# A change to a kernel

A Trainium2 kernel in raw Bass. Each change is traced through the code before it is run; then its result is given, and at the end why.

## The inputs

From the reference program:

~~~python
kernel_name = 'mk_prb_d1_jaxref_r8_33c943'
~~~

The reference program's inputs, by name, type and shape:

~~~text
L0_attn_hidden_states: float32 [16, 512, 128]
L0_attn_Wq: float32 [128, 128]
L0_attn_bq: float32 [128]
L0_attn_Wk: float32 [32, 128]
L0_attn_bk: float32 [32]
L0_attn_Wv: float32 [32, 128]
L0_attn_bv: float32 [32]
L0_attn_Wo: float32 [128, 128]
L0_attn_bo: float32 [128]
L0_ffn_w_gate: float32 [352, 128]
L0_ffn_w_up: float32 [352, 128]
L0_ffn_w_down: float32 [128, 352]
~~~

## The kernel

This version passes the check below. Parts that the changes do not touch are left out, as marked.

~~~python
import concourse.bass as bass
from concourse import mybir
from contextlib import ExitStack
F32 = mybir.dt.float32
BF16 = mybir.dt.bfloat16
U32 = mybir.dt.uint32
ALU = mybir.AluOpType
ACT = mybir.ActivationFunctionType
AX = mybir.AxisListType
P = 128
NB, S, D = 16, 512, 128
H, KV = 16, 4
HD = D // H
GH = H // KV
TT = S // P
FF = 352
FCH = [(0, 128), (128, 128), (256, 96)]
QB = 16
NPROD = 9
KC = NPROD * HD
KM = KC + 3
SLOTS = H * TT // 2
TILES = H * TT
NS = 4
NP = 16
SCALE = 1.0 / float(HD) ** 0.5
EPS = 1e-5
MAGIC = float(1 << 22)
SIXTH = 1.0 / 6.0
SIXTH_HIGH = SIXTH * (1.0 + 2.0 ** -22)
TINY = 1e-12
EXPO, HALF = 0x7F800000, 0x00400000
UNITS = {1: ("xqT", 0, 0), 2: ("gate", 0, 0), 3: ("up", 0, 0), 4: ("xnT", 2, 0),
         5: ("gate", 0, 1), 6: ("up", 0, 1), 7: ("mT", 0, 3), 8: ("q", 2, 0), 9: ("qrot", 2, 0),
         10: ("gate", 0, 2), 11: ("up", 0, 2), 12: ("k", 2, 0), 13: ("v", 2, 0),
         14: ("gate", 0, 3), 15: ("up", 0, 3), 20: ("out", -1, 0), 23: ("mT", 1, 0),
         25: ("mT", 1, 1), 28: ("hT", 0, 0), 29: ("hT", 0, 1), 30: ("hT", 0, 2), 31: ("mT", 1, 2)}
STAGE = {"mT": "B", "xnT": "A", "q": "A", "qrot": "A", "k": "A", "v": "A", "xqT": "F",
         "gate": "F", "up": "F", "hT": "F", "out": "O"}
PER = {"mT": KV, "xnT": 1, "q": 1, "qrot": 1, "k": 1, "v": 1, "xqT": 1, "gate": TT, "up": TT,
       "hT": 3, "out": 1}
def stages(i):
    return ("A" * (i + 2 < NB) + "B" * (0 <= i + 1 < NB) + "C" * (0 <= i < NB)
            + "F" * (0 <= i < NB) + "O" * (0 <= i - 1 < NB))
def units(i, st):
    out = {}
    for n, (kind, db, k) in UNITS.items():
        on = STAGE[kind] in st
        if kind == "mT" and db == 0:
            on = "C" in st
        if on:
            out[n] = (kind, i + db, k)
    return out
# ... lines 54 to 57 left out
def block_kernel(nc, x, wqT, wqrT, wkkT, wvT, woT, bq2, bk2, bv_rows, bo_rows, ctx_rows, w_ffn,
                 rope_q, rope_k, eye, q_scr, k_scr, d_scr, out):
    ctx = ExitStack()
    with ctx:
        def sb(name, shape, dt=F32):
            return ctx.enter_context(nc.sbuf_tensor(name, shape, dt))
        def ps(name, shape):
            return ctx.enter_context(nc.psum_tensor(name, shape, F32))
        def sem(name):
            return ctx.enter_context(nc.semaphore(name))
        x_all = sb("x_all", [P, NB * TT, D])
        mv_all = sb("mv_all", [P, NB * TT, 2])
        std_all = sb("std_all", [P, NB * TT])
        rstd_all = sb("rstd_all", [P, NB * TT])
        eps = sb("eps", [P, 1])
        ident = sb("ident", [P, P])
# ... lines 74 to 77 left out
        wo = sb("wo", [P, D])
# ... lines 79 to 84 left out
        WC = 6 * P + FF
        wst = sb("wst", [P, 4, WC // QB])
        wgT = sb("wgT", [P, FF])
        wuT = sb("wuT", [P, FF])
        wdT = sb("wdT", [P, 3, D])
        xnA = sb("xnA", [P, TT, D])
        xnT = sb("xnT", [P, S])
        qc = sb("qc", [P, S])
        qs = sb("qs", [P, S])
# ... lines 94 to 98 left out
        vstage = sb("vstage", [P, TT, 32])
        Q = sb("Q", [KM, 2, H, S], BF16)
        K = sb("K", [KM, 2, KV, S], BF16)
        V = sb("V", [P, 2, TT, KV, 32])
        negm = sb("negm", [P, KV, GH * TT])
# ... lines 104 to 111 left out
        craw = sb("craw", [P, 2, S])
        cm = sb("cm", [P, 2, S])
        rows = sb("rows", [P, 2])
        dsum = sb("dsum", [P, 64])
        drec = sb("drec", [P, 64])
        rep = sb("rep", [P, S])
        ctxn = sb("ctxn", [P, S])
        xnF = sb("xnF", [P, S])
        xmag = sb("xmag", [P, S])
        xst = sb("xst", [P, 4, S // QB])
        xqT = sb("xqT", [P, S])
# ... lines 123 to 125 left out
        up = sb("up", [P, 2, FF])
        hh = sb("hh", [P, TT, FF])
        hmag = sb("hmag", [P, TT, FF])
        hst = sb("hst", [P, 4, TT * FF // QB])
        hT = sb("hT", [P, 3, S])
        xb = sb("xb", [P, TT, D])
        ob = sb("ob", [P, S])
        scT = ps("scT", [P, 2, S])
        sc = ps("sc", [P, NS, S])
        cps = ps("cps", [P, S])
        misc = ps("misc", [P, S])
        misc_b = misc[:, :].bitcast(BF16)
        ready = {k: sem(f"{k}_ready") for k in PER}
        taken = {k: sem(f"{k}_taken") for k in PER}
# ... lines 140 to 152 left out
        s_pv = sem("pv_done")
        s_sc = sem("scores_ready")
        s_max = sem("max_done")
        s_ctx = sem("context_copied")
        s_xnA = sem("xnA_ready")
        s_u = sem("gated_done")
        s_qadd0 = sem("q_sum_done")
        s_ones = sem("ones_set")
# ... lines 161 to 171 left out
        s_vp = sem("v_placed")
# ... lines 173 to 176 left out
        s_drec = sem("denominators_inverted")
        s_rep = sem("inverses_spread")
        s_ctxn = sem("context_ready")
        s_cmerge = sem("context_merged")
        s_xnF = sem("xnF_ready")
        s_xam = sem("x_blockmax")
        s_xs = sem("x_scale")
        s_xr = sem("x_rscale")
        s_xv = sem("x_scaled")
        s_xm1 = sem("x_exponent")
        s_xm = sem("x_magic")
        s_xt = sem("x_rounding")
        s_xq = sem("xq_ready")
# ... lines 190 to 201 left out
        s_held_pool = sem("waits_of_gpsimd")
        def blocks(ap):
            return ap.rearrange("p (n b) -> p n b", b=QB)
        def each(ap):
            return ap.unsqueeze(2).broadcast_to([P, ap.shape[1], QB])
        counted = {}
        def held(eng, s, v):
            eng.wait_ge(s, v)
            if not isinstance(v, int) and eng in counted:
                eng.sem_inc(counted[eng], 1)
        def gate(eng, s, v):
            if not (isinstance(v, int) and v <= 0):
                held(eng, s, v)
        def past(b):
            return not isinstance(b, int) or b >= 2
        def nth(unit):
            kind, b, k = unit
            return b * PER[kind] + k + 1
        def iterate(eng, body):
            for i in (-2, -1, 0):
                body(i, i % 2, stages(i))
            with eng.Fori(0, (NB - 4) // 2) as j:
                body(2 * j + 1, 1, "ABCFO")
                body(2 * j + 2, 0, "ABCFO")
            for i in range(NB - 3, NB + 1):
                body(i, i % 2, stages(i))
        def repeated(scr, offset, n, step, width, inner=None):
            lead = [[0, 3], [step, n]] if inner is None else [[step, n], [0, inner]]
            return bass.AP(tensor=scr.tensor, offset=offset, ap=lead + [[1, width]])
        def gather_sums(sp, b, gp):
            held(sp, s_ctx, 4 * b + 2 * gp + 1)
            gate(sp, s_drec, b)
            sp.dma_start(dsum[64 * gp:64 * gp + 64, :],
                         craw[HD * (1 - gp):P:16, gp, :]).then_inc(s_dsum, 16)
        block = ctx.enter_context(nc.Block())
        @block.sync
# ... lines 238 to 266 left out
            def body(i, par, st):
                if "O" in st:
                    gather_sums(sp, i - 1, 1)
                    held(sp, s_drec, i)
                    gate(sp, s_rep, 16 * (i - 1))
                    for gp in range(2):
                        sp.dma_start(d_scr[:, gp, :], drec[64 * gp:64 * gp + 64, :]).then_inc(s_dw, 16)
                    held(sp, s_dw, 2 * 16 * i)
                    gate(sp, s_ctxn, i - 1)
                    sp.dma_start(rep[:, :], repeated(d_scr, 0, 16, S, S, inner=HD)).then_inc(s_rep, 16)
                if "C" in st:
                    load_max(i, par, KV - 1)
                if "A" in st:
                    for g in range(KV):
                        gate(sp, s_q[g], 16 * (i + 2))
                    store_q(i + 2, 0)
                    held(sp, taken["k"], i + 3)
                    gate(sp, s_kadd, i + 2)
                    sp.dma_start(ksin[:, :], kk[32:64, :]).then_inc(s_kk, 16)
                    store_q(i + 2, 1)
                    store_q(i + 2, 2)
                    load_q(i + 2, par, 0)
                    load_q(i + 2, par, 1)
                if "C" in st:
                    gather_sums(sp, i, 0)
                if "O" in st:
                    held(sp, taken["out"], i)
                    sp.dma_start(out[i - 1], ob[:, :]).then_inc(s_out, 16)
                if "A" in st:
                    held(sp, s_kp, 3 * (i + 3))
                    for half in range(2):
                        gate(sp, s_k[half], 3 * 16 * (i + 2))
                    sp.dma_start(k_scr.rearrange("b r t -> r b t"), kp[:, :, :]).then_inc(s_kw, 16)
                if "B" in st:
                    load_max(i + 1, 1 - par, 0)
                if "A" in st:
                    held(sp, s_kw, 16 * (i + 3))
                    load_k(i + 2, par, 0)
                    load_q(i + 2, par, 2)
                if "B" in st:
                    load_max(i + 1, 1 - par, 1)
                    load_max(i + 1, 1 - par, 2)
                if "A" in st:
                    load_q(i + 2, par, 3)
                    load_k(i + 2, par, 1)
# ... lines 312 to 314 left out
        def _(pe):
# ... lines 316 to 318 left out
            for k, (r, n) in enumerate(FCH):
# ... lines 320 to 322 left out
                last = nc.tensor.transpose(sc[0:n, 2, k * P:k * P + P],
                                           wf[:, 6 * P + r:6 * P + r + n], ident[:, :])
            last.then_inc(s_wT, 1)
            def unit(u):
                kind, b, k = u
                if kind == "mT":
                    pe.wait_ge(s_mp, 3 * (KV * b + k + 1))
                    return nc.tensor.transpose(misc_b[:, 0:P],
                                               mp[:, :, :].rearrange("p a n -> p (a n)"), identb[:, :])
                if kind == "xnT":
                    pe.wait_ge(s_xnA, b + 1)
                    for t in range(TT):
                        last = nc.tensor.transpose(misc[:, t * P:t * P + P], xnA[:, t, :], ident[:, :])
                    return last
                if kind == "q":
                    pe.wait_ge(taken["xnT"], b + 1)
                    return nc.tensor.matmul(misc[:, :], wq[:, :], xnT[:, :], start=True, stop=True)
                if kind == "qrot":
                    return nc.tensor.matmul(misc[:, :], wqr[:, :], xnT[:, :], start=True, stop=True)
                if kind == "k":
                    return nc.tensor.matmul(misc[0:64, :], wkk[:, :], xnT[:, :], start=True, stop=True)
                if kind == "v":
                    for t in range(TT):
                        last = nc.tensor.matmul(misc[:, 32 * t:32 * t + 32], xnT[:, t * P:t * P + P],
                                                wv[:, :], start=True, stop=True)
                    return last
                if kind == "xqT":
                    pe.wait_ge(s_xq, b + 1)
                    for t in range(TT):
                        last = nc.tensor.transpose(misc[:, t * P:t * P + P],
                                                   xnF[:, t * P:t * P + P], ident[:, :])
                    return last
                if kind in ("gate", "up"):
                    if k == 0 and kind == "gate":
                        pe.wait_ge(taken["xqT"], b + 1)
                        pe.wait_ge(s_wTc, 3)
                    return nc.tensor.matmul(misc[:, 0:FF], xqT[:, k * P:k * P + P],
                                            (wgT if kind == "gate" else wuT)[:, :],
                                            start=True, stop=True)
                if kind == "hT":
                    if k == 0:
                        pe.wait_ge(s_hq, 2 * b + 2)
                    r, n = FCH[k]
                    for t in range(TT):
                        last = nc.tensor.transpose(misc[0:n, t * P:t * P + P], hh[:, t, r:r + n],
                                                   ident[:, :])
                    return last
                pe.wait_ge(s_ctxn, b + 1)
                pe.wait_ge(taken["hT"], 3 * b + 3)
                for t in range(TT):
                    o = misc[:, t * P:t * P + P]
                    nc.tensor.matmul(o, ctxn[:, t * P:t * P + P], wo[:, :], start=True, stop=False)
                    for c, (r, n) in enumerate(FCH):
                        last = nc.tensor.matmul(o, hT[0:n, c, t * P:t * P + P], wdT[0:n, c, :],
                                                start=False, stop=c == 2)
                return last
            def scores(b, par, q):
                h, t = q // TT, q % TT
                if q % 16 == 0:
                    pe.wait_ge(s_q[h // GH], 16 * (b + 1))
                    if q % 32 == 0:
                        pe.wait_ge(s_k[h // GH // 2], 3 * 16 * (b + 1))
                if q < NS and isinstance(b, int) and b == 0:
                    pe.wait_ge(s_wTc, 3)
                gate(pe, s_max, TILES * b + q - NS + 1)
                nc.tensor.matmul(sc[:, q % NS, :], Q[0:KC, par, h, t * P:t * P + P],
                                 K[0:KC, par, h // GH, :], start=True, stop=True).then_inc(s_sc, 1)
            def scoresT(b, par, e):
                g, c, j = e // 16, e // GH % TT, e % GH
                if e % 16 == 0:
                    pe.wait_ge(s_m[g], 16 * (b + 1))
                gate(pe, s_exp, TILES * b + e - 1)
                nc.tensor.matmul(scT[:, e % 2, :], K[0:KM, par, g, c * P:c * P + P],
                                 Q[0:KM, par, GH * g + j, :], start=True, stop=True).then_inc(s_scT, 1)
            def context(b, par, m):
                g, c = m // 4, m % 4
                if m == 0:
                    pe.wait_ge(s_vp, b + 1)
                if m % 8 == 0:
                    gate(pe, s_ctx, 4 * b + m // 4)
                pe.wait_ge(s_exp, TILES * b + 4 * m + 4)
                for j in range(GH):
                    last = nc.tensor.matmul(cps[32 * j:32 * j + 32, :], V[:, par, c, g, :],
                                            probs[:, (4 * m + j) % NP, :],
                                            start=m % 8 == 0, stop=m % 8 == 7,
                                            tile_position=(0, 32 * j))
                last.then_inc(s_pv, 1)
            def body(i, par, st):
                us = units(i, st)
                prev = before(i)
                for n in range(0, SLOTS, 2):
                    for what, k in (("T", 0), ("s", 0), ("u", 0), ("T", 1), ("s", 1), ("s", 2),
                                    ("T", 2), ("c", 0), ("T", 3), ("s", 3), ("u", 1)):
                        if what == "T" and "C" in st:
                            scoresT(i, par, 2 * n + k)
                        if what == "s" and "B" in st:
                            scores(i + 1, 1 - par, 2 * n + k)
                        if what == "c" and "C" in st and n:
                            context(i, par, n // 2 - 1)
                        if what == "u" and n + k in us:
                            u = us[n + k]
                            if prev:
                                pe.wait_ge(taken[prev[0]], nth(prev))
                            unit(u).then_inc(ready[u[0]], 1)
                            prev = u
                if "C" in st:
                    context(i, par, SLOTS // 2 - 1)
            iterate(pe, body)
        @block.scalar
        def _(act):
# ... lines 433 to 443 left out
            def take(u):
                kind, b, k = u
                act.wait_ge(ready[kind], nth(u))
                if kind == "mT":
                    if k == 0:
                        gate(act, s_m[KV - 1], 16 * b)
                    else:
                        act.wait_ge(s_m[k - 1], 16 * (b + 1))
                    nc.scalar.copy(mrow[:, :], misc_b[0:3 * GH * TT, 0:P]).then_inc(taken[kind], 1)
                elif kind == "xnT":
                    gate(act, ready["v"], b)
                    nc.scalar.copy(xnT[:, :], misc[:, :]).then_inc(taken[kind], 1)
                elif kind == "xqT":
                    gate(act, ready["up"], TT * b)
                    nc.scalar.copy(xqT[:, :], misc[:, :]).then_inc(taken[kind], 1)
                elif kind == "gate":
                    gate(act, s_u, TT * b + k - 1)
                    nc.scalar.copy(gs[:, k % 2, :], misc[:, 0:FF])
                    nc.scalar.activation(th[:, k % 2, :], misc[:, 0:FF], ACT.Tanh,
                                         scale=0.5).then_inc(taken[kind], 1)
                elif kind == "up":
                    gate(act, s_h, TT * b + k - 1)
                    nc.scalar.mul(up[:, k % 2, :], misc[:, 0:FF], 0.5).then_inc(taken[kind], 1)
                elif kind == "hT":
                    gate(act, ready["out"], b)
                    n = FCH[k][1]
                    nc.scalar.copy(hT[0:n, k, :], misc[0:n, :]).then_inc(taken[kind], 1)
            def exponential(b, e):
                act.wait_ge(s_scT, TILES * b + e + 1)
                if e % GH == 0:
                    gate(act, s_pv, 16 * b + (e - NP) // GH + 1)
                nc.scalar.activation(probs[:, e % NP, :], scT[:, e % 2, :], ACT.Exp,
                                     scale=SCALE).then_inc(s_exp, 1)
            def copy_context(b, gp):
                act.wait_ge(s_pv, 16 * b + 8 * gp + 8)
                if gp == 0:
                    gate(act, s_ctxn, b)
                    gate(act, s_dsum, 16 * 2 * b)
                nc.scalar.copy(craw[:, gp, :], cps[:, :]).then_inc(s_ctx, 1)
                nc.scalar.mul(cm[:, gp, :], cps[:, :], rows[:, gp:gp + 1]).then_inc(s_ctx, 1)
            def body(i, par, st):
                us = units(i, st)
                if "O" in st:
                    copy_context(i - 1, 1)
                for n in range(SLOTS):
                    if "C" in st:
                        exponential(i, 2 * n)
                        if n % 2:
                            exponential(i, 2 * n + 1)
                    if n in us and us[n][0] in ("mT", "xnT", "xqT", "gate", "up", "hT"):
                        take(us[n])
                    if "C" in st and n % 2 == 0:
                        exponential(i, 2 * n + 1)
                    if "C" in st and n == 18:
                        copy_context(i, 0)
            iterate(act, body)
        @block.vector
        def _(dve):
            nc.vector.memset(eps[:], EPS).then_inc(s_set, 1)
            for b in range(NB):
                dve.wait_ge(s_x[b], 16)
# ... lines 505 to 510 left out
            def scales(st, amax):
                nc.vector.tensor_scalar(st[:, 1, :], amax, SIXTH, TINY, ALU.mult, ALU.max)
                return nc.vector.tensor_scalar(st[:, 2, :], amax, SIXTH_HIGH, TINY,
                                               ALU.mult, ALU.max)
            def exponent(mag, v):
                return nc.vector.tensor_scalar(mag.bitcast(U32), v.bitcast(U32), EXPO, HALF,
                                               ALU.bitwise_and, ALU.bitwise_or)
            def magic(mag):
                return nc.vector.tensor_scalar(mag, mag, 1.5, MAGIC, ALU.max, ALU.mult)
# ... lines 520 to 535 left out
            dve.wait_ge(s_std, 1)
            nc.vector.reciprocal(rstd_all[:, :], std_all[:, :]).then_inc(s_rstd, 1)
            dve.wait_ge(s_rstd, 1)
            dve.wait_ge(s_w, 16 * 13)
            dve.wait_ge(s_ones, 6)
            def normalise(dst, b):
                for t in range(TT):
                    r = bass.ds(TT * b + t, 1)
                    last = nc.vector.tensor_scalar(dst(t), x_all[:, r, :], mv_all[:, r, 0],
                                                   rstd_all[:, r], ALU.subtract, ALU.mult)
                return last
            def maximum(b, q):
                h, t = q // TT, q % TT
                g = h // GH
                if q % 16 == 0:
                    gate(dve, s_mp, 3 * (KV * (b - 1) + g + 1))
                dve.wait_ge(s_sc, 64 * b + q + 1)
                col = (h % GH) * TT + t
                nc.vector.tensor_reduce(negm[:, g, col:col + 1], sc[:, q % NS, :], AX.X, ALU.max,
                                        negate=True).then_inc(s_max, 1)
            def take(u):
                kind, b, k = u
                if kind not in ("q", "qrot", "k", "v", "gate", "out"):
                    return
                dve.wait_ge((taken if kind == "gate" else ready)[kind], nth(u))
                if kind == "q":
                    gate(dve, s_qp, 3 * b)
                    nc.vector.scalar_tensor_tensor(qc[:, :], misc[:, :], bqs[:, 0:1], rq[:, 0, :],
                                                   ALU.add, ALU.mult).then_inc(taken[kind], 1)
                elif kind == "qrot":
                    nc.vector.scalar_tensor_tensor(qs[:, :], misc[:, :], bqs[:, 1:2], rq[:, 1, :],
                                                   ALU.add, ALU.mult).then_inc(taken[kind], 1)
                elif kind == "k":
                    gate(dve, s_kadd, b)
                    nc.vector.scalar_tensor_tensor(kk[:, :], misc[0:64, :], bks[:, 0:1], rk[:, :],
                                                   ALU.add, ALU.mult).then_inc(taken[kind], 1)
                elif kind == "v":
                    gate(dve, s_vp, b)
                    nc.vector.tensor_tensor(vstage[:, :, :],
                                            misc[:, 0:TT * 32].rearrange("p (t n) -> p t n", t=TT),
                                            bv[:, :, :], ALU.add).then_inc(taken[kind], 1)
                elif kind == "gate":
                    gate(dve, s_h, TT * b + k - 1)
                    nc.vector.scalar_tensor_tensor(gt[:, k % 2, :], th[:, k % 2, :], 1.0,
                                                   gs[:, k % 2, :], ALU.add,
                                                   ALU.mult).then_inc(s_u, 1)
                else:
                    dve.wait_ge(s_xb, b + 1)
                    gate(dve, s_out, 16 * b)
                    nc.vector.tensor_tensor(ob[:, :], misc[:, :],
                                            xb[:, :, :].rearrange("p t c -> p (t c)"),
                                            ALU.add).then_inc(taken[kind], 1)
            def place_v(b, par):
                dve.wait_ge(taken["v"], b + 1)
                gate(dve, s_pv, 16 * (b - 1))
                for g in range(KV):
                    c = 16 * (g % 2) + HD * (g // 2)
                    last = nc.vector.tensor_copy(V[:, par, :, g, c:c + HD],
                                                 vstage[:, :, HD * g:HD * g + HD])
                last.then_inc(s_vp, 1)
            def hidden_scales(b, half):
                n = 2 * FF // QB
                a, r = slice(n * half, n * half + n), slice(2 * half, 2 * half + 2)
                k = 2 * b + half
                dve.wait_ge(s_h, TT * b + 2 * half + 2)
                gate(dve, s_hq, k - 1)
                nc.vector.tensor_reduce(hst[:, 0, a], blocks(hh[:, r, :].rearrange("p t f -> p (t f)")),
                                        AX.X, ALU.max, apply_absolute_value=True).then_inc(s_ham, 1)
                dve.wait_ge(s_ham, k + 1)
                scales(hst[:, :, a], hst[:, 0, a]).then_inc(s_hs, 1)
                dve.wait_ge(s_hs, k + 1)
                nc.vector.reciprocal(hst[:, 3, a], hst[:, 2, a]).then_inc(s_hr, 1)
            def hidden_magic(b, half):
                r = slice(2 * half, 2 * half + 2)
                k = 2 * b + half
                dve.wait_ge(s_hv, k + 1)
                m = hmag[:, r, :].rearrange("p t f -> p (t f)")
                exponent(m, hh[:, r, :].rearrange("p t f -> p (t f)")).then_inc(s_hm1, 1)
                dve.wait_ge(s_hm1, k + 1)
                magic(m).then_inc(s_hm, 1)
            def input_scales(b):
                gate(dve, ready["xqT"], b)
                normalise(lambda t: xnF[:, t * P:t * P + P].unsqueeze(1), b).then_inc(s_xnF, 1)
                dve.wait_ge(s_xnF, b + 1)
                nc.vector.tensor_reduce(xst[:, 0, :], blocks(xnF[:, :]), AX.X, ALU.max,
                                        apply_absolute_value=True).then_inc(s_xam, 1)
                dve.wait_ge(s_xam, b + 1)
                scales(xst[:, :, :], xst[:, 0, :]).then_inc(s_xs, 1)
                dve.wait_ge(s_xs, b + 1)
                nc.vector.reciprocal(xst[:, 3, :], xst[:, 2, :]).then_inc(s_xr, 1)
            def input_magic(b):
                dve.wait_ge(s_xv, b + 1)
                exponent(xmag[:, :], xnF[:, :]).then_inc(s_xm1, 1)
                dve.wait_ge(s_xm1, b + 1)
                magic(xmag[:, :]).then_inc(s_xm, 1)
            def invert_sums(b):
                dve.wait_ge(s_dsum, 2 * 16 * (b + 1))
                gate(dve, s_dw, 2 * 16 * b)
                nc.vector.reciprocal(drec[:, :], dsum[:, :]).then_inc(s_drec, 1)
            def body(i, par, st):
                us = units(i, st)
                for n in range(SLOTS):
                    if "B" in st:
                        maximum(i + 1, 2 * n)
                        if n % 2:
                            maximum(i + 1, 2 * n + 1)
                    if n in us:
                        take(us[n])
                    if n == 0 and "A" in st:
                        gate(dve, ready["xnT"], i + 2)
                        normalise(lambda t: xnA[:, t:t + 1, :], i + 2).then_inc(s_xnA, 1)
                    if n == 4 and "O" in st:
                        invert_sums(i - 1)
                    if "B" in st:
                        if n == 7:
                            place_v(i + 1, 1 - par)
                        if n == 21:
                            input_scales(i + 1)
                        if n == 26:
                            input_magic(i + 1)
                    if "F" in st:
                        if n in (9, 19):
                            hidden_scales(i, n // 10)
                        if n in (12, 24):
                            hidden_magic(i, n // 16)
                    if "B" in st and n % 2 == 0:
                        maximum(i + 1, 2 * n + 1)
            iterate(dve, body)
        @block.gpsimd
        def _(pool):
# ... lines 666 to 677 left out
            def split(src, res, parts, s_step, n, s_part):
                for j in range(3):
                    ins = nc.gpsimd.tensor_scalar(parts(j), src if j == 0 else res, 1.0, 0.0,
                                                  ALU.mult, ALU.add)
                    ins.then_inc(s_part, 1)
                    if j < 2:
                        held(pool, s_part, 3 * n + j + 1)
                        nc.gpsimd.tensor_tensor(res, src if j == 0 else res, parts(j),
                                                ALU.subtract).then_inc(s_step, 1)
                        held(pool, s_step, 2 * n + j + 1)
            def split_max(b, g):
                n = KV * b + g
                held(pool, s_max, 64 * b + 16 * g + 16)
                gate(pool, ready["mT"], n)
                split(negm[:, g, :], mres[:, :], lambda j: mp[:, j, :], s_mr1, n, s_mp)
            def split_q(b):
                held(pool, taken["qrot"], b + 1)
                nc.gpsimd.tensor_tensor(qs[:, :], qc[:, :], qs[:, :], ALU.add).then_inc(s_qadd0, 1)
                held(pool, s_qadd0, b + 1)
                gate(pool, s_qw, 3 * 16 * b)
                split(qs[:, :], qs[:, :], lambda j: qp[:, j, :], s_qr1, b, s_qp)
            def split_k(b):
                held(pool, s_kk, 16 * (b + 1))
                nc.gpsimd.tensor_tensor(kres[:, :], kk[0:32, :], ksin[:, :], ALU.add).then_inc(s_kadd, 1)
                held(pool, s_kadd, b + 1)
                gate(pool, s_kw, 16 * b)
                split(kres[:, :], kres[:, :], lambda j: kp[:, j, :], s_kr1, b, s_kp)
            def quotient(v, st, s):
                nc.gpsimd.tensor_tensor(blocks(v), blocks(v), each(st[:, 3, :]), ALU.mult).then_inc(s, 1)
            def rounding(v, mag, st, s_t, k, s_q):
                nc.gpsimd.tensor_tensor(v, v, mag, ALU.add).then_inc(s_t, 1)
                held(pool, s_t, 2 * k + 1)
                nc.gpsimd.tensor_tensor(v, v, mag, ALU.subtract).then_inc(s_t, 1)
                held(pool, s_t, 2 * k + 2)
                nc.gpsimd.tensor_tensor(blocks(v), blocks(v), each(st[:, 1, :]), ALU.mult).then_inc(s_q, 1)
            def hidden(b, k):
                held(pool, s_u, TT * b + k + 1)
                held(pool, taken["up"], TT * b + k + 1)
                if k == 0:
                    gate(pool, ready["hT"], 3 * b)
                nc.gpsimd.tensor_tensor(hh[:, k, :], gt[:, k % 2, :], up[:, k % 2, :],
                                        ALU.mult).then_inc(s_h, 1)
            def half(b, j):
                n = 2 * FF // QB
                return (hh[:, 2 * j:2 * j + 2, :].rearrange("p t f -> p (t f)"),
                        hmag[:, 2 * j:2 * j + 2, :].rearrange("p t f -> p (t f)"),
                        hst[:, :, n * j:n * j + n], 2 * b + j)
            def quotient_h(b, j):
                v, _, st4, k = half(b, j)
                held(pool, s_hr, k + 1)
                quotient(v, st4, s_hv)
            def rounding_h(b, j):
                v, mag, st4, k = half(b, j)
                held(pool, s_hm, k + 1)
                rounding(v, mag, st4, s_ht, k, s_hq)
            def residual(b):
                gate(pool, taken["out"], b)
                nc.gpsimd.tensor_tensor(xb[:, :, :], x_all[:, bass.ds(TT * b, TT), :],
                                        bo[:, :].unsqueeze(1).broadcast_to([P, TT, D]),
                                        ALU.add).then_inc(s_xb, 1)
            def divide_context(b):
                held(pool, s_ctx, 4 * b + 4)
                gate(pool, ready["out"], b)
                nc.gpsimd.tensor_tensor(ctxn[:, :], cm[:, 0, :], cm[:, 1, :], ALU.add).then_inc(s_cmerge, 1)
                held(pool, s_cmerge, b + 1)
                held(pool, s_rep, 16 * (b + 1))
                nc.gpsimd.tensor_tensor(ctxn[:, :], ctxn[:, :], rep[:, :], ALU.mult).then_inc(s_ctxn, 1)
            def body(i, par, st):
                if "C" in st:
                    split_max(i, KV - 1)
                if "F" in st:
                    hidden(i, 0)
                    hidden(i, 1)
                if "O" in st:
                    residual(i - 1)
                    divide_context(i - 1)
                if "F" in st:
                    quotient_h(i, 0)
                if "A" in st:
                    split_q(i + 2)
                if "F" in st:
                    rounding_h(i, 0)
                    hidden(i, 2)
                    hidden(i, 3)
                if "A" in st:
                    split_k(i + 2)
                if "B" in st:
                    split_max(i + 1, 0)
                if "F" in st:
                    quotient_h(i, 1)
                if "B" in st:
                    held(pool, s_xr, i + 2)
                    quotient(xnF[:, :], xst, s_xv)
                    split_max(i + 1, 1)
                if "F" in st:
                    rounding_h(i, 1)
                if "B" in st:
                    held(pool, s_xm, i + 2)
                    rounding(xnF[:, :], xmag[:, :], xst, s_xt, i + 1, s_xq)
                    split_max(i + 1, 2)
            iterate(pool, body)
def _rope_tables():
    import numpy as np
    inv = (1.0 / 10000.0 ** (np.arange(0, HD, 2, dtype=np.float32) / np.float32(HD))).astype(np.float32)
    token = (4 * np.arange(P)[None, :] + np.arange(TT)[:, None]).reshape(-1).astype(np.float32)
    angle = token[None, :] * np.concatenate([inv, inv])[:, None].astype(np.float32)
    cos, sin = np.cos(angle).astype(np.float32), np.sin(angle).astype(np.float32)
    sin[:HD // 2] *= -1
    rq = np.stack([np.tile(np.repeat(t, GH, axis=0), (KV, 1)) for t in (cos, sin)], axis=1)
    rk = np.concatenate([np.repeat(cos, KV, axis=0), np.repeat(sin, KV, axis=0)], axis=0)
    return np.ascontiguousarray(rq), np.ascontiguousarray(rk)
def kernel(**inputs):
# ... lines 790 to 801 left out
    wo = a["Wo"].T.reshape(2, 2, GH, HD, D).transpose(2, 1, 0, 3, 4).reshape(P, D)
# ... lines 803 to 818 left out
    args = [nc.dram_tensor(n, v.shape, mybir.dt.from_np(v.dtype), kind="ExternalInput").ap()
            for n, v in arrays.items()]
    q_scr = nc.dram_tensor("q_scr", (KV, 3, 32, S), BF16, kind="Internal").ap()
    k_scr = nc.dram_tensor("k_scr", (3, 32, S), BF16, kind="Internal").ap()
    d_scr = nc.dram_tensor("d_scr", (8, 2, S), F32, kind="Internal").ap()
    out = nc.dram_tensor("out", (NB, P, TT * D), F32, kind="ExternalOutput").ap()
# ... lines 825 to 829 left out
~~~

## The check

Each version is built for the chip and then run in the instruction-level simulator with its race detector on. The run must end, and the outputs must be finite and agree with the reference within bounds. A version can fail by a data race, a semaphore race, a deadlock, NaN or inf, wrong values, a read of memory that it has not written, or a refusal by the build. The simulator fills memory that was never written with NaN and refuses most reads of bytes that still belong to an earlier tile.

## Change 1, to the kernel above

~~~diff
--- before.py
+++ after.py
@@ -33,12 +33,12 @@
 UNITS = {1: ("xqT", 0, 0), 2: ("gate", 0, 0), 3: ("up", 0, 0), 4: ("xnT", 2, 0),
          5: ("gate", 0, 1), 6: ("up", 0, 1), 7: ("mT", 0, 3), 8: ("q", 2, 0), 9: ("qrot", 2, 0),
          10: ("gate", 0, 2), 11: ("up", 0, 2), 12: ("k", 2, 0), 13: ("v", 2, 0),
-         14: ("gate", 0, 3), 15: ("up", 0, 3), 20: ("out", -1, 0), 23: ("mT", 1, 0),
+         14: ("gate", 0, 3), 15: ("up", 0, 3), 20: ("out", -1, 0), 18: ("outT", -1, 0), 23: ("mT", 1, 0),
          25: ("mT", 1, 1), 28: ("hT", 0, 0), 29: ("hT", 0, 1), 30: ("hT", 0, 2), 31: ("mT", 1, 2)}
 STAGE = {"mT": "B", "xnT": "A", "q": "A", "qrot": "A", "k": "A", "v": "A", "xqT": "F",
-         "gate": "F", "up": "F", "hT": "F", "out": "O"}
+         "gate": "F", "up": "F", "hT": "F", "outT": "O", "out": "O"}
 PER = {"mT": KV, "xnT": 1, "q": 1, "qrot": 1, "k": 1, "v": 1, "xqT": 1, "gate": TT, "up": TT,
-       "hT": 3, "out": 1}
+       "hT": 3, "outT": 1, "out": 1}
 def stages(i):
     return ("A" * (i + 2 < NB) + "B" * (0 <= i + 1 < NB) + "C" * (0 <= i < NB)
             + "F" * (0 <= i < NB) + "O" * (0 <= i - 1 < NB))
@@ -87,7 +87,7 @@
         wgT = sb("wgT", [P, FF])
         wuT = sb("wuT", [P, FF])
         wdT = sb("wdT", [P, 3, D])
-        xnA = sb("xnA", [P, TT, D])
+        xn = sb("xn", [P, 2, TT, D])
         xnT = sb("xnT", [P, S])
         qc = sb("qc", [P, S])
         qs = sb("qs", [P, S])
@@ -116,7 +116,6 @@
         drec = sb("drec", [P, 64])
         rep = sb("rep", [P, S])
         ctxn = sb("ctxn", [P, S])
-        xnF = sb("xnF", [P, S])
         xmag = sb("xmag", [P, S])
         xst = sb("xst", [P, 4, S // QB])
         xqT = sb("xqT", [P, S])
@@ -129,6 +128,7 @@
         hst = sb("hst", [P, 4, TT * FF // QB])
         hT = sb("hT", [P, 3, S])
         xb = sb("xb", [P, TT, D])
+        oT = sb("oT", [P, S])
         ob = sb("ob", [P, S])
         scT = ps("scT", [P, 2, S])
         sc = ps("sc", [P, NS, S])
@@ -154,7 +154,7 @@
         s_sc = sem("scores_ready")
         s_max = sem("max_done")
         s_ctx = sem("context_copied")
-        s_xnA = sem("xnA_ready")
+        s_xn = sem("xn_ready")
         s_u = sem("gated_done")
         s_qadd0 = sem("q_sum_done")
         s_ones = sem("ones_set")
@@ -177,8 +177,8 @@
         s_drec = sem("denominators_inverted")
         s_rep = sem("inverses_spread")
         s_ctxn = sem("context_ready")
+        s_cm = sem("context_masked")
         s_cmerge = sem("context_merged")
-        s_xnF = sem("xnF_ready")
         s_xam = sem("x_blockmax")
         s_xs = sem("x_scale")
         s_xr = sem("x_rscale")
@@ -204,6 +204,8 @@
             return ap.rearrange("p (n b) -> p n b", b=QB)
         def each(ap):
             return ap.unsqueeze(2).broadcast_to([P, ap.shape[1], QB])
+        def flat(par):
+            return xn[:, par, :, :].rearrange("p t c -> p (t c)")
         counted = {}
         def held(eng, s, v):
             eng.wait_ge(s, v)
@@ -229,7 +231,7 @@
             lead = [[0, 3], [step, n]] if inner is None else [[step, n], [0, inner]]
             return bass.AP(tensor=scr.tensor, offset=offset, ap=lead + [[1, width]])
         def gather_sums(sp, b, gp):
-            held(sp, s_ctx, 4 * b + 2 * gp + 1)
+            held(sp, s_ctx, 2 * b + gp + 1)
             gate(sp, s_drec, b)
             sp.dma_start(dsum[64 * gp:64 * gp + 64, :],
                          craw[HD * (1 - gp):P:16, gp, :]).then_inc(s_dsum, 16)
@@ -323,16 +325,17 @@
                 last = nc.tensor.transpose(sc[0:n, 2, k * P:k * P + P],
                                            wf[:, 6 * P + r:6 * P + r + n], ident[:, :])
             last.then_inc(s_wT, 1)
-            def unit(u):
+            def unit(u, par):
                 kind, b, k = u
                 if kind == "mT":
                     pe.wait_ge(s_mp, 3 * (KV * b + k + 1))
                     return nc.tensor.transpose(misc_b[:, 0:P],
                                                mp[:, :, :].rearrange("p a n -> p (a n)"), identb[:, :])
                 if kind == "xnT":
-                    pe.wait_ge(s_xnA, b + 1)
+                    pe.wait_ge(s_xn, b + 1)
                     for t in range(TT):
-                        last = nc.tensor.transpose(misc[:, t * P:t * P + P], xnA[:, t, :], ident[:, :])
+                        last = nc.tensor.transpose(misc[:, t * P:t * P + P], xn[:, par, t, :],
+                                                   ident[:, :])
                     return last
                 if kind == "q":
                     pe.wait_ge(taken["xnT"], b + 1)
@@ -350,7 +353,7 @@
                     pe.wait_ge(s_xq, b + 1)
                     for t in range(TT):
                         last = nc.tensor.transpose(misc[:, t * P:t * P + P],
-                                                   xnF[:, t * P:t * P + P], ident[:, :])
+                                                   xn[:, par, t, :], ident[:, :])
                     return last
                 if kind in ("gate", "up"):
                     if k == 0 and kind == "gate":
@@ -367,14 +370,17 @@
                         last = nc.tensor.transpose(misc[0:n, t * P:t * P + P], hh[:, t, r:r + n],
                                                    ident[:, :])
                     return last
-                pe.wait_ge(s_ctxn, b + 1)
-                pe.wait_ge(taken["hT"], 3 * b + 3)
+                if kind == "outT":
+                    pe.wait_ge(s_ctxn, b + 1)
+                    pe.wait_ge(taken["hT"], 3 * b + 3)
+                    nc.tensor.matmul(misc[:, :], wo[:, :], ctxn[:, :], start=True, stop=False)
+                    for c, (r, n) in enumerate(FCH):
+                        last = nc.tensor.matmul(misc[:, :], wdT[0:n, c, :], hT[0:n, c, :],
+                                                start=False, stop=c == 2)
+                    return last
                 for t in range(TT):
-                    o = misc[:, t * P:t * P + P]
-                    nc.tensor.matmul(o, ctxn[:, t * P:t * P + P], wo[:, :], start=True, stop=False)
-                    for c, (r, n) in enumerate(FCH):
-                        last = nc.tensor.matmul(o, hT[0:n, c, t * P:t * P + P], wdT[0:n, c, :],
-                                                start=False, stop=c == 2)
+                    last = nc.tensor.transpose(misc[:, t * P:t * P + P], oT[:, t * P:t * P + P],
+                                               ident[:, :])
                 return last
             def scores(b, par, q):
                 h, t = q // TT, q % TT
@@ -384,7 +390,7 @@
                         pe.wait_ge(s_k[h // GH // 2], 3 * 16 * (b + 1))
                 if q < NS and isinstance(b, int) and b == 0:
                     pe.wait_ge(s_wTc, 3)
-                gate(pe, s_max, TILES * b + q - NS + 1)
+                gate(pe, s_max, 32 * b + (q - NS) // 2 + 1)
                 nc.tensor.matmul(sc[:, q % NS, :], Q[0:KC, par, h, t * P:t * P + P],
                                  K[0:KC, par, h // GH, :], start=True, stop=True).then_inc(s_sc, 1)
             def scoresT(b, par, e):
@@ -399,7 +405,7 @@
                 if m == 0:
                     pe.wait_ge(s_vp, b + 1)
                 if m % 8 == 0:
-                    gate(pe, s_ctx, 4 * b + m // 4)
+                    gate(pe, s_ctx, 2 * b + m // 8)
                 pe.wait_ge(s_exp, TILES * b + 4 * m + 4)
                 for j in range(GH):
                     last = nc.tensor.matmul(cps[32 * j:32 * j + 32, :], V[:, par, c, g, :],
@@ -423,7 +429,7 @@
                             u = us[n + k]
                             if prev:
                                 pe.wait_ge(taken[prev[0]], nth(prev))
-                            unit(u).then_inc(ready[u[0]], 1)
+                            unit(u, par).then_inc(ready[u[0]], 1)
                             prev = u
                 if "C" in st:
                     context(i, par, SLOTS // 2 - 1)
@@ -464,8 +470,11 @@
                 elif kind == "up":
                     gate(act, s_h, TT * b + k - 1)
                     nc.scalar.mul(up[:, k % 2, :], misc[:, 0:FF], 0.5).then_inc(taken[kind], 1)
+                elif kind == "outT":
+                    gate(act, ready["out"], b)
+                    nc.scalar.copy(oT[:, :], misc[:, :]).then_inc(taken[kind], 1)
                 elif kind == "hT":
-                    gate(act, ready["out"], b)
+                    gate(act, ready["outT"], b)
                     n = FCH[k][1]
                     nc.scalar.copy(hT[0:n, k, :], misc[0:n, :]).then_inc(taken[kind], 1)
             def exponential(b, e):
@@ -477,10 +486,9 @@
             def copy_context(b, gp):
                 act.wait_ge(s_pv, 16 * b + 8 * gp + 8)
                 if gp == 0:
-                    gate(act, s_ctxn, b)
+                    gate(act, s_cm, 2 * b)
                     gate(act, s_dsum, 16 * 2 * b)
                 nc.scalar.copy(craw[:, gp, :], cps[:, :]).then_inc(s_ctx, 1)
-                nc.scalar.mul(cm[:, gp, :], cps[:, :], rows[:, gp:gp + 1]).then_inc(s_ctx, 1)
             def body(i, par, st):
                 us = units(i, st)
                 if "O" in st:
@@ -488,14 +496,14 @@
                 for n in range(SLOTS):
                     if "C" in st:
                         exponential(i, 2 * n)
+                        if n == 17:
+                            copy_context(i, 0)
                         if n % 2:
                             exponential(i, 2 * n + 1)
-                    if n in us and us[n][0] in ("mT", "xnT", "xqT", "gate", "up", "hT"):
+                    if n in us and us[n][0] in ("mT", "xnT", "xqT", "gate", "up", "hT", "outT"):
                         take(us[n])
                     if "C" in st and n % 2 == 0:
                         exponential(i, 2 * n + 1)
-                    if "C" in st and n == 18:
-                        copy_context(i, 0)
             iterate(act, body)
         @block.vector
         def _(dve):
@@ -538,21 +546,24 @@
             dve.wait_ge(s_rstd, 1)
             dve.wait_ge(s_w, 16 * 13)
             dve.wait_ge(s_ones, 6)
-            def normalise(dst, b):
+            def normalise(b, par):
+                gate(dve, ready["xqT"], b - 1)
                 for t in range(TT):
                     r = bass.ds(TT * b + t, 1)
-                    last = nc.vector.tensor_scalar(dst(t), x_all[:, r, :], mv_all[:, r, 0],
-                                                   rstd_all[:, r], ALU.subtract, ALU.mult)
-                return last
-            def maximum(b, q):
+                    last = nc.vector.tensor_scalar(xn[:, par, t:t + 1, :], x_all[:, r, :],
+                                                   mv_all[:, r, 0], rstd_all[:, r],
+                                                   ALU.subtract, ALU.mult)
+                last.then_inc(s_xn, 1)
+            def maximum(b, n):
+                q = 2 * n
                 h, t = q // TT, q % TT
                 g = h // GH
                 if q % 16 == 0:
                     gate(dve, s_mp, 3 * (KV * (b - 1) + g + 1))
-                dve.wait_ge(s_sc, 64 * b + q + 1)
+                dve.wait_ge(s_sc, TILES * b + q + 2)
                 col = (h % GH) * TT + t
-                nc.vector.tensor_reduce(negm[:, g, col:col + 1], sc[:, q % NS, :], AX.X, ALU.max,
-                                        negate=True).then_inc(s_max, 1)
+                nc.vector.tensor_reduce(negm[:, g, col:col + 2], sc[:, q % NS:q % NS + 2, :], AX.X,
+                                        ALU.max, negate=True).then_inc(s_max, 1)
             def take(u):
                 kind, b, k = u
                 if kind not in ("q", "qrot", "k", "v", "gate", "out"):
@@ -585,14 +596,6 @@
                     nc.vector.tensor_tensor(ob[:, :], misc[:, :],
                                             xb[:, :, :].rearrange("p t c -> p (t c)"),
                                             ALU.add).then_inc(taken[kind], 1)
-            def place_v(b, par):
-                dve.wait_ge(taken["v"], b + 1)
-                gate(dve, s_pv, 16 * (b - 1))
-                for g in range(KV):
-                    c = 16 * (g % 2) + HD * (g // 2)
-                    last = nc.vector.tensor_copy(V[:, par, :, g, c:c + HD],
-                                                 vstage[:, :, HD * g:HD * g + HD])
-                last.then_inc(s_vp, 1)
             def hidden_scales(b, half):
                 n = 2 * FF // QB
                 a, r = slice(n * half, n * half + n), slice(2 * half, 2 * half + 2)
@@ -613,19 +616,18 @@
                 exponent(m, hh[:, r, :].rearrange("p t f -> p (t f)")).then_inc(s_hm1, 1)
                 dve.wait_ge(s_hm1, k + 1)
                 magic(m).then_inc(s_hm, 1)
-            def input_scales(b):
-                gate(dve, ready["xqT"], b)
-                normalise(lambda t: xnF[:, t * P:t * P + P].unsqueeze(1), b).then_inc(s_xnF, 1)
-                dve.wait_ge(s_xnF, b + 1)
-                nc.vector.tensor_reduce(xst[:, 0, :], blocks(xnF[:, :]), AX.X, ALU.max,
+            def input_scales(b, par):
+                dve.wait_ge(s_xn, b + 1)
+                gate(dve, s_xq, b)
+                nc.vector.tensor_reduce(xst[:, 0, :], blocks(flat(par)), AX.X, ALU.max,
                                         apply_absolute_value=True).then_inc(s_xam, 1)
                 dve.wait_ge(s_xam, b + 1)
                 scales(xst[:, :, :], xst[:, 0, :]).then_inc(s_xs, 1)
                 dve.wait_ge(s_xs, b + 1)
                 nc.vector.reciprocal(xst[:, 3, :], xst[:, 2, :]).then_inc(s_xr, 1)
-            def input_magic(b):
+            def input_magic(b, par):
                 dve.wait_ge(s_xv, b + 1)
-                exponent(xmag[:, :], xnF[:, :]).then_inc(s_xm1, 1)
+                exponent(xmag[:, :], flat(par)).then_inc(s_xm1, 1)
                 dve.wait_ge(s_xm1, b + 1)
                 magic(xmag[:, :]).then_inc(s_xm, 1)
             def invert_sums(b):
@@ -635,31 +637,26 @@
             def body(i, par, st):
                 us = units(i, st)
                 for n in range(SLOTS):
-                    if "B" in st:
-                        maximum(i + 1, 2 * n)
-                        if n % 2:
-                            maximum(i + 1, 2 * n + 1)
+                    if "B" in st and n % 2:
+                        maximum(i + 1, n)
                     if n in us:
                         take(us[n])
-                    if n == 0 and "A" in st:
-                        gate(dve, ready["xnT"], i + 2)
-                        normalise(lambda t: xnA[:, t:t + 1, :], i + 2).then_inc(s_xnA, 1)
+                    if n == 1 and "A" in st:
+                        normalise(i + 2, par)
                     if n == 4 and "O" in st:
                         invert_sums(i - 1)
                     if "B" in st:
-                        if n == 7:
-                            place_v(i + 1, 1 - par)
                         if n == 21:
-                            input_scales(i + 1)
+                            input_scales(i + 1, 1 - par)
                         if n == 26:
-                            input_magic(i + 1)
+                            input_magic(i + 1, 1 - par)
                     if "F" in st:
                         if n in (9, 19):
                             hidden_scales(i, n // 10)
                         if n in (12, 24):
                             hidden_magic(i, n // 16)
                     if "B" in st and n % 2 == 0:
-                        maximum(i + 1, 2 * n + 1)
+                        maximum(i + 1, n)
             iterate(dve, body)
         @block.gpsimd
         def _(pool):
@@ -687,7 +684,7 @@
                         held(pool, s_step, 2 * n + j + 1)
             def split_max(b, g):
                 n = KV * b + g
-                held(pool, s_max, 64 * b + 16 * g + 16)
+                held(pool, s_max, 32 * b + 8 * g + 8)
                 gate(pool, ready["mT"], n)
                 split(negm[:, g, :], mres[:, :], lambda j: mp[:, j, :], s_mr1, n, s_mp)
             def split_q(b):
@@ -730,14 +727,26 @@
                 v, mag, st4, k = half(b, j)
                 held(pool, s_hm, k + 1)
                 rounding(v, mag, st4, s_ht, k, s_hq)
+            def place_v(b, par):
+                held(pool, taken["v"], b + 1)
+                gate(pool, s_pv, 16 * (b - 1))
+                for g in range(KV):
+                    c = 16 * (g % 2) + HD * (g // 2)
+                    last = nc.gpsimd.tensor_copy(V[:, par, :, g, c:c + HD],
+                                                 vstage[:, :, HD * g:HD * g + HD])
+                last.then_inc(s_vp, 1)
             def residual(b):
                 gate(pool, taken["out"], b)
                 nc.gpsimd.tensor_tensor(xb[:, :, :], x_all[:, bass.ds(TT * b, TT), :],
                                         bo[:, :].unsqueeze(1).broadcast_to([P, TT, D]),
                                         ALU.add).then_inc(s_xb, 1)
+            def mask_context(b, gp):
+                held(pool, s_ctx, 2 * b + gp + 1)
+                nc.gpsimd.tensor_scalar(cm[:, gp, :], craw[:, gp, :], rows[:, gp:gp + 1], 0.0,
+                                        ALU.mult, ALU.add).then_inc(s_cm, 1)
             def divide_context(b):
-                held(pool, s_ctx, 4 * b + 4)
-                gate(pool, ready["out"], b)
+                held(pool, s_cm, 2 * b + 2)
+                gate(pool, ready["outT"], b)
                 nc.gpsimd.tensor_tensor(ctxn[:, :], cm[:, 0, :], cm[:, 1, :], ALU.add).then_inc(s_cmerge, 1)
                 held(pool, s_cmerge, b + 1)
                 held(pool, s_rep, 16 * (b + 1))
@@ -748,9 +757,12 @@
                 if "F" in st:
                     hidden(i, 0)
                     hidden(i, 1)
+                if "B" in st:
+                    place_v(i + 1, 1 - par)
                 if "O" in st:
+                    mask_context(i - 1, 1)
+                    divide_context(i - 1)
                     residual(i - 1)
-                    divide_context(i - 1)
                 if "F" in st:
                     quotient_h(i, 0)
                 if "A" in st:
@@ -763,17 +775,20 @@
                     split_k(i + 2)
                 if "B" in st:
                     split_max(i + 1, 0)
+                if "C" in st:
+                    mask_context(i, 0)
                 if "F" in st:
                     quotient_h(i, 1)
                 if "B" in st:
                     held(pool, s_xr, i + 2)
-                    quotient(xnF[:, :], xst, s_xv)
+                    held(pool, ready["xnT"], i + 2)
+                    quotient(flat(1 - par), xst, s_xv)
                     split_max(i + 1, 1)
                 if "F" in st:
                     rounding_h(i, 1)
                 if "B" in st:
                     held(pool, s_xm, i + 2)
-                    rounding(xnF[:, :], xmag[:, :], xst, s_xt, i + 1, s_xq)
+                    rounding(flat(1 - par), xmag[:, :], xst, s_xt, i + 1, s_xq)
                     split_max(i + 1, 2)
             iterate(pool, body)
 def _rope_tables():
~~~

### Trace

1. Hunks in order.
   - `UNITS`/`STAGE`/`PER`: unit 18 `outT`.
   - `xnA`, `xnF` become `xn[P,2,TT,D]`; `oT` is new.
   - Semaphores: `s_xn` replaces two, `s_cm` is new, and `ready`/`taken` gain `outT`.
   - `flat(par)` is added; `gather_sums` waits on a halved `s_ctx`.
   - PE: `unit(u, par)`, projection into `misc` transposed then turned back, new `s_max` and `s_ctx` counts.
   - ACT: `oT` copy, `copy_context` without the `cm` multiply and at n == 17.
   - DVE: `normalise` into `xn`, paired `maximum`, no `place_v`.
   - Pool: `place_v`, `mask_context`, `quotient`/`rounding` on `flat(1 - par)`.

2. Unit order. The dict lists 20 before 18, but PE looks up `n + k in us`, so slot 18 precedes 20. `before` is left out. At i=15 the last unit is 30 and at i=-1..14 it is 31, by insertion or by number; i=-2 has no `O`. The odd insertion could only be last for i=16, which has no successor.

3. `outT` arithmetic. Old: `ctxn[:, tile]` stationary, `wo` moving, giving [token, D]. New: `wo` stationary, `ctxn` moving, giving [D, 512 tokens]; `wdT[0:n,c,:]` with `hT[0:n,c,:]` contracts the same n rows. Only the first matmul has `start=True`, and it covers all 512 columns of the bank, so the later three add everywhere, matching the first-matmul rule in the Trainium skill's page "PSUM — Partial Sum Buffer". The four fp32 transposes give `misc[:, t*P:...]` as [token, D], the layout `ob` expects.

4. Is `oT` written before `out` reads it? The `out` branch has no own wait, but `prev` at slot 20 is `outT`, so `pe.wait_ge(taken["outT"], b+1)` precedes it, incremented by the ACT copy into `oT`. That also frees `misc`. Rewriting `oT` waits `ready["out"] >= b`. `hT` and `ctxn` are now last read by `outT`, and both gates became `ready["outT"]`. DVE's `take` tuple lacks `outT`; ACT's has it.

5. Paired maximum. Pair n reads banks 2n%4 and 2n%4+1 after `s_sc >= 64b + 2n + 2`. `col` is even, so `col:col+2` stays within one head; output [P,2] matches the reduced input. Spanning two banks in one read is allowed by the Trainium skill's page "Advanced Engine Details and Errata". PE gate: q=0 gives 32b-1, so the previous block's pair 30 (q 60, 61, slots 0, 1) is done; q=2 gives 32b, pair 31; q=4 gives 32b+1, pair 0; q=63 gives 32b+30, pair 29 (q 58, 59, slots 2, 3). Each bank is freed by its own pair. `split_max` waits 32b+8g+8, eight pairs per group.

6. Can the pairing stall? At n=8 DVE takes `q` before `maximum(8)`. PE's slot 8 follows score q=16, which needs pair 6. At n=9, `maximum(9)` needs q=19, gated on pair 7, and s3 precedes the odd unit. At n=1, `maximum(1)` needs q=3, issued before unit 1, and `normalise` then waits for unit 1. Unit 1 needs `s_xq` and slot 31 from the iteration before. PE's n=2 scores need pair 0, already past. No cycle.

7. `xn` life. Block b lives in b%2. Trips: i=-2 writes block 0 in half 0 with gate value -1, skipped; i=-1 writes block 1 in half 1 with gate 0, skipped; i=0 writes block 2 in half 0 after `ready["xqT"] >= 1`, the last reader of block 0. A loop trip i=5, par 1 writes block 7 after `xqT` count 6. PE's `xnT` (block i+2) and `xqT` (block i) both use `par`, consistent.

8. Does the in-place quotient overwrite `xn` before `xnT` reads it? Block i+1 is transposed in trip i-1, and Pool holds `ready["xnT"] >= i+2` as well as `s_xr >= i+2`, which follows the DVE reduce. `exponent` reads after `s_xv`; `xqT` reads after `s_xq`. Reuse of `xst` and `xmag` was behind `ready["xqT"]`; it is now `gate(dve, s_xq, b)`, which the last Pool reader increments.

9. Context. `s_ctx` now rises twice per block: `gather_sums` waits 2b+gp+1, PE 2b+m//8 (m=0: 2b; m=8: 2b+1), the masks 2b+gp+1. `craw` is rewritten after `s_cm >= 2b` and `s_dsum >= 32b`, so both its readers have finished. `cm` is read by `divide_context` after `s_cm >= 2b+2`, and that add is held by `s_cmerge` before any later mask writes. `craw` is SBUF, so Pool may read it. `cm` keeps the value craw*rows.

10. Moving `copy_context(i,0)` to n=17: it waits for `s_pv` 16i+8, context m=7 at PE n=16. PE issues T 34, then m=7, which waits `s_exp` 64i+32. ACT has run exponential 34 and does not need T 35, which follows m=7. No deadlock. `s_cm >= 2i` comes from `mask_context(i-1, 1)`, early in Pool's trip i.

11. Pool order. `place_v(i+1)` waits `taken["v"] >= i+2`, produced in trip i-1, and `s_pv >= 16i`, finished at the end of PE's trip i-1. DVE's v at slot 13 waits `s_vp >= i+2`, after `hidden(i,1)` needing slots 5 and 6 only. `divide_context` needs `s_rep`, hence DVE's `invert_sums` at n=4 and SP's first lines. `mask_context(i,0)` needs ACT n=17, while the things behind it feed DVE n >= 24 and PE slots 25 onwards; mT at 23 comes from `split_max(i+1,0)`, ahead of it. PE slot 18 needs `s_ctxn` for i-1, earlier still.

12. Do the removed DVE waits leave Pool unordered against set-up of `V` and `rows`? DVE passes `s_ones` 6 and `s_w` 16*13 before any `taken["v"]`, and Pool's `place_v` holds that, ahead of every mask. Which semaphore covers `rows` is in left-out lines. Which engines are put in `counted`, for the counting in `gate`/`held`, is also left out.

13. Last trip i=16: mask(15,1), divide, residual, unit 18, unit 20; the counts end at `s_cm` 32 and `outT` 16. SBUF grows by 2 KiB per partition; semaphores by two net.

14. No fault was found in the printed lines. The riskiest new access is the Pool quotient writing `xn` in place, since two transposes read those bytes; `held(pool, ready["xnT"], i + 2)` and the `ready["xqT"]` gate in `normalise` close it. The forecast is a pass, the remaining doubt being the left-out lines.

Verdict before the run: it passes the check (chance of passing: 84 in 100).

### Result

The version passed the check.

## Why change 1 passed

A near version deadlocked:

~~~text
DeadlockException: Deadlock detected!
simulate(): machine quiescent with 41 timeline(s) still parked — deadlock:
  core 0 I-12033: parked on SemWait { wait: SyncWait { sync_type: semaphore, id: 157, ant_name: Some("gated_done"), wait_mode: sem_ge_imm, wait_value: Some(4), wait_reg: None }, receive_overhead_ns: 8 }
  core 0 I-1259: parked on SemWait { wait: SyncWait { sync_type: semaphore, id: 117, ant_name: Some("v_taken"), wait_mode: sem_ge_imm, wait_value: Some(3), wait_reg: None }, receive_overhead_ns: 29 }
[cut]
~~~

From that version to this one:

~~~diff
--- before.py
+++ after.py
@@ -758,4 +758,6 @@
                     hidden(i, 0)
                     hidden(i, 1)
+                if "B" in st:
+                    place_v(i + 1, 1 - par)
                 if "O" in st:
                     mask_context(i - 1, 1)
@@ -773,5 +775,4 @@
                     split_k(i + 2)
                 if "B" in st:
-                    place_v(i + 1, 1 - par)
                     split_max(i + 1, 0)
                 if "C" in st:
~~~

The riskiest point is `place_v`, moved from Vector's slot 7 to Pool. In the trip i=0, Vector takes v for block 2 at slot 13 behind `gate(dve, s_vp, b)`, so `s_vp` must reach 2, which `place_v(1)` supplies. Here `place_v(i + 1, 1 - par)` follows `hidden(i, 1)`, which needs only gate slot 5 and up slot 6, so Pool arrives in time. Its own waits, `taken["v"]` >= 2 and `s_pv` gate value 0, are met.

The near version put it after `split_k(i + 2)`, hence after `hidden(i, 3)`. That call waits `s_u` >= 4, matching the message's `gated_done` wait for 4. The fourth increment is Vector's gate k=3 at slot 14, behind slot 13 in Vector's order. Slot 13 waits for `s_vp` 2, behind `hidden(0, 3)` in Pool's order: a cycle. The `v_taken` wait for 3 is likely PE's `pe.wait_ge(taken[prev[0]], nth(prev))` before unit 14, whose `prev` is v of block 2. Earlier, Vector's own slot 7 preceded slot 13, which protected the passing kernel. The rule comes from the code: each engine's program order plus semaphore counts.

On a chip. No chip run of this version is shown, and a pass in the simulator leaves that open.

The trace in hindsight. The forecast was right. Step 11 decided it: it sets `s_vp >= i+2` at slot 13 against `hidden(i,1)` needing slots 5 and 6, which is the order the near version broke; it did not spell out the cycle through `hidden(i,3)`. One false step: step 6, "PE's n=2 scores need pair 0, already past". Pair 0 is enough only for q=4 and 5; q=6 and 7 have gate count 32b+2, so they need pair 1 too. `maximum(1)` precedes `normalise` at n=1, so the conclusion stands. Step 2 rested on the left-out `before`, and step 12 on left-out set-up waits for `rows`; the pass settles both for the simulator only.

To carry over. When work moves to another engine's in-order queue, list what its new predecessors wait for, and check that none of those needs the semaphore the moved work raises; here, `place_v` had to precede `hidden(i, 3)`.
